# A change to a kernel

A Trainium2 kernel in Tile for eight cores. Each change is traced through the code before it is run; then its result is given, and at the end why.

## The inputs

From the reference program:

~~~python
kernel_name = 'mk_rec_standalone_d1_rec_9885f0'
~~~

The reference program's inputs, by name, type and shape, before any split over the cores:

~~~text
r_inputs: bfloat16 [4096, 201, 64]
L0_rec_att_bn_gamma: bfloat16 [192]
L0_rec_att_bn_beta: bfloat16 [192]
L0_rec_att_bn_mean: bfloat16 [192]
L0_rec_att_bn_var: bfloat16 [192]
L0_rec_att_W1: bfloat16 [192, 128]
L0_rec_att_b1: bfloat16 [128]
L0_rec_att_W2: bfloat16 [128, 64]
L0_rec_att_b2: bfloat16 [64]
L0_rec_att_W3: bfloat16 [64, 1]
L0_rec_att_b3: bfloat16 [1]
L0_rec_din_bn_gamma: bfloat16 [128]
L0_rec_din_bn_beta: bfloat16 [128]
L0_rec_din_bn_mean: bfloat16 [128]
L0_rec_din_bn_var: bfloat16 [128]
L0_rec_din_W1: bfloat16 [128, 200]
L0_rec_din_b1: bfloat16 [200]
L0_rec_din_W2: bfloat16 [200, 80]
L0_rec_din_b2: bfloat16 [80]
L0_rec_f_W: bfloat16 [80, 1]
L0_rec_f_b: bfloat16 [1]
~~~

## The kernel

This version passes the check below.

~~~python
from contextlib import ExitStack
import concourse.tile as tile
from concourse import bass, mybir
from concourse import dve_ops
BF = mybir.dt.bfloat16
F32 = mybir.dt.float32
ALU = mybir.AluOpType
ACTF = mybir.ActivationFunctionType
ENG = mybir.EngineType
NB = 512
BLK = 32
NBLK = NB // BLK
SL = 50
IB = 25
NI = NBLK * IB
CH = 4
NCH = NI // CH
G = 2
EPS = 0.001
SLOPE = 0.0003
XTB = 7
WARM = 6
BIG = 3.4028234663852886e38
def input_shard_spec():
    return {"r_inputs": (("core_a", "core_b", "hbm"), None, None)}
def col(v):
    return v.rearrange("(p o) -> p o", o=1)
def kernel(tc, ins, outs):
    nc = tc.nc
    x = ins["r_inputs"]
    P = {k[len("L0_rec_"):]: v for k, v in ins.items() if k != "r_inputs"}
    out = outs[0]
    with ExitStack() as es:
        es.enter_context(nc.allow_non_contiguous_dma(reason="small parameter vectors"))
        es.enter_context(nc.allow_low_precision(reason="bf16 activations"))
        cst = es.enter_context(tc.sbuf_pool(name="cst", bufs=1))
        xnp = es.enter_context(tc.sbuf_pool(name="xn", bufs=9))
        xtp = es.enter_context(tc.sbuf_pool(name="xt", bufs=5))
        h1p = es.enter_context(tc.sbuf_pool(name="h1", bufs=3))
        h2p = es.enter_context(tc.sbuf_pool(name="h2", bufs=11))
        xcp = es.enter_context(tc.sbuf_pool(name="xc", bufs=2))
        aip = es.enter_context(tc.sbuf_pool(name="ai", bufs=2))
        map_ = es.enter_context(tc.sbuf_pool(name="ma", bufs=2))
        psp = es.enter_context(tc.psum_pool(name="psp", bufs=1))
        pa = [psp.tile([128, 512], F32, name=f"pa{r}") for r in range(2)]
        pb = psp.tile([128, 2, 512], F32, name="pb")
        p2 = [psp.tile([128, 512], F32, name=f"p2{q}") for q in range(2)]
        zw = psp.tile([128, 512], F32, name="zw")
        px = psp.tile([128, 512], F32, name="px")
        es.enter_context(tc.manual_schedule(engines={ENG.PE, ENG.Activation, ENG.DVE, ENG.Pool}))
        xn, xt = [None] * NBLK, [None] * NBLK
        def xsrc(k):
            return x[k * BLK:(k + 1) * BLK, 0:200, :].rearrange("b (j s) d -> b j (s d)", j=4)
        def load(k):
            xn[k] = xnp.tile([128, SL * 64], BF, name="xn")
            nc.sync.dma_start(out=xn[k][:], in_=xsrc(k))
        def flip(k):
            if k in cut:
                xt[k] = []
                for a, b in ((0, cut[k]), (cut[k], IB)):
                    xt[k].append(cst.tile([128, b - a, 128], BF, name=f"xt{k}_{a}"))
                    nc.sync.dma_start_transpose(out=xt[k][-1][:], in_=xn[k][:, a * 128:b * 128])
                return
            xt[k] = xtp.tile([128, IB, 128], BF, name="xt")
            nc.sync.dma_start_transpose(out=xt[k][:], in_=xn[k][:])
        def row(v):
            return v.rearrange("(o p) -> o p", o=1)
        def twice(v):
            return v.unsqueeze(0).to_broadcast([2] + list(v.shape))
        cut = {1: 11, 2: 10, 3: 13}
        cuts = [0, 8, 16, IB]
        pieces = list(zip(cuts, cuts[1:]))
        xn0 = [cst.tile([128, b - a, 128], BF, name=f"xn0{a}") for a, b in pieces]
        xt0 = [cst.tile([128, b - a, 128], BF, name=f"xt0{a}") for a, b in pieces]
        def load0(q):
            a, b = pieces[q]
            nc.sync.dma_start(out=xn0[q][:].rearrange("p i q -> p (i q)"), in_=xsrc(0)[:, :, a * 128:b * 128])
        vgv = cst.tile([2, 192], BF, name="vgv")
        vbm = cst.tile([2, 192], BF, name="vbm")
        w1 = cst.tile([128, 3, 128], BF, name="w1")
        news = cst.tile([128, 4, 64], BF, name="news")
        w2 = cst.tile([128, 64], BF, name="w2")
        b2 = cst.tile([128, 1], BF, name="b2")
        nc.scalar.dma_start(out=vgv[1:2, :], in_=row(P["att_bn_var"]))
        nc.gpsimd.dma_start(out=vgv[0:1, :], in_=row(P["att_bn_gamma"]))
        b1z = cst.tile([1, 128], BF, name="b1z")
        load0(0)
        for r in range(2):
            (nc.scalar if r else nc.sync).dma_start(out=w1[r * 64:(r + 1) * 64],
                                                    in_=P["att_W1"].rearrange("(c p) h -> p c h", p=64))
        nc.gpsimd.dma_start(out=vbm[0:1, :], in_=row(P["att_bn_beta"]))
        nc.gpsimd.dma_start(out=vbm[1:2, :], in_=row(P["att_bn_mean"]))
        nc.sync.dma_start(out=news[:], in_=x[:, 200, :].rearrange("(n p) d -> p n d", p=128))
        load0(1)
        load0(2)
        nc.scalar.dma_start(out=w2[:], in_=P["att_W2"][:, :])
        nc.scalar.preload_act_table_set("sigmoid_and_others")
        def fetch(k):
            for n in (k, k + 1) if k == 1 else (k + 1,):
                if n < NBLK:
                    load(n)
            flip(k)
        for k in range(1, XTB - 1):
            fetch(k)
        ident = cst.tile([128, 128], BF, name="ident")
        nc.vector.memset(ident[:], 1.0)
        nc.gpsimd.affine_select(out=ident[:], in_=ident[:], compare_op=ALU.is_equal, fill=0.0, base=0,
                                pattern=[[-1, 128]], channel_multiplier=1)
        nc.gpsimd.dma_start(out=b1z[:], in_=row(P["att_b1"]))
        half = cst.tile([128, 3], F32, name="half")
        nc.vector.memset(half[:], -0.5)
        mask = cst.tile([128, BLK], BF, name="mask")
        nc.vector.memset(mask[:], 1.0)
        newst = cst.tile([65, NB], BF, name="newst")
        nc.vector.memset(newst[64:65, :], 1.0)
        mask1 = cst.tile([1, BLK], BF, name="mask1")
        nc.vector.memset(mask1[:], 1.0)
        warm = cst.tile([128, 512], BF, name="warm")
        nc.vector.memset(warm[:], 0.0)
        for _ in range(WARM):
            nc.tensor.matmul(p2[1][:], warm[:, 0:128], warm[:], start=True, stop=True)
        def flip0(q, i, bank, j):
            nc.tensor.transpose(bank[:].bitcast(BF)[:, j * 128:(j + 1) * 128], xn0[q][:, i, :], ident[:])
        pv = zw[:, 0:64].bitcast(BF)
        av = [cst.tile([128, 3, 2], F32, name=f"av{q}") for q in range(2)]
        def columns(v, q):
            for c in range(3):
                for r in range(2):
                    nc.tensor.transpose(pv[r * 64:(r + 1) * 64, 6 * q + 2 * c:6 * q + 2 * c + 2],
                                        v[:, c * 64:(c + 1) * 64], ident[0:2, 0:2])
            nc.vector.tensor_copy(out=av[q][:], in_=pv[:, 6 * q:6 * q + 6].rearrange("p (c q) -> p c q", q=2))
        columns(vgv, 0)
        ve = cst.tile([128, 3], F32, name="ve")
        nc.vector.tensor_scalar(out=ve[:], in0=av[0][:, :, 1], scalar1=EPS, scalar2=None, op0=ALU.add)
        rs_ = [cst.tile([128, 2], F32, name="rs0"), cst.tile([128, 1], F32, name="rs1")]
        nc.gpsimd.tensor_tensor(out=rs_[0][:], in0=ve[:, 0:2], in1=half[:, 0:2], op=ALU.pow)
        nc.gpsimd.tensor_tensor(out=rs_[1][:], in0=ve[:, 2:3], in1=half[:, 2:3], op=ALU.pow)
        for i in range(8):
            flip0(0, i, px, i)
        nc.scalar.copy(out=xt0[0][:], in_=px[:].bitcast(BF).rearrange("p (i q) -> p i q", q=128))
        wg = cst.tile([128, 2, 128], F32, name="wg")
        for c in (1, 0):
            nc.vector.tensor_scalar(out=wg[:, c, :], in0=w1[:, c, :], scalar1=av[0][:, c, 0:1], scalar2=None,
                                    op0=ALU.mult)
        columns(vbm, 1)
        pn = p2[0][0:64, 0:256].bitcast(BF)
        for n in range(4):
            nc.tensor.transpose(pn[:, n * 128:(n + 1) * 128], news[:, n, :], ident[:])
        nc.scalar.copy(out=newst[0:64, 0:NB], in_=pn)
        for i in range(8):
            flip0(1, i, p2[1], i)
        nc.scalar.copy(out=xt0[1][:], in_=p2[1][:].bitcast(BF).rearrange("p (i q) -> p i q", q=128))
        tb = cst.tile([128, 128], F32, name="tb")
        nc.vector.tensor_scalar(out=tb[:], in0=wg[:, 1, :], scalar1=rs_[0][:, 1:2], scalar2=None, op0=ALU.mult)
        aw = cst.tile([128, 128], BF, name="aw")
        nc.vector.scalar_tensor_tensor(out=aw[:], in0=wg[:, 0, :], scalar=rs_[0][:, 0:1], in1=tb[:],
                                       op0=ALU.mult, op1=ALU.subtract)
        sc = cst.tile([64, 3], F32, name="sc")
        nc.vector.tensor_mul(out=sc[:, 0:2], in0=rs_[0][0:64, :], in1=av[0][0:64, 0:2, 0])
        nc.vector.tensor_mul(out=sc[:, 2:3], in0=rs_[1][0:64, :], in1=av[0][0:64, 2:3, 0])
        bw = cst.tile([65, 128], BF, name="bw")
        sh = cst.tile([64, 3], F32, name="sh")
        shb = cst.tile([64, 3], BF, name="shb")
        nc.vector.tensor_mul(out=sh[:], in0=sc[:], in1=av[1][0:64, :, 1])
        nc.vector.tensor_sub(out=shb[:], in0=av[1][0:64, :, 0], in1=sh[:])
        nc.vector.scalar_tensor_tensor(out=bw[0:64, :], in0=w1[0:64, 2, :], scalar=sc[:, 2:3], in1=tb[0:64, :],
                                       op0=ALU.mult, op1=ALU.add)
        i64 = cst.tile([128, 64], BF, name="i64")
        nc.gpsimd.tensor_add(out=i64[:], in0=ident[:, 0:64], in1=ident[:, 64:128])
        ind = [cst.tile([128, CH, 32, 4], BF, name=f"ind{q}") for q in range(2)]
        def indicator(q):
            for i in range(CH):
                nc.gpsimd.tensor_copy(out=ind[q][:, i, :, :],
                                      in_=i64[:, q * 32:(q + 1) * 32].unsqueeze(2).to_broadcast([128, 32, 4]))
        indicator(0)
        w3 = cst.tile([128, 1], BF, name="w3")
        b3 = cst.tile([128, 1], BF, name="b3")
        for r in range(2):
            nc.gpsimd.dma_start(out=b2[r * 64:(r + 1) * 64, :], in_=col(P["att_b2"]))
        for r in range(2):
            nc.gpsimd.dma_start(out=w3[r * 64:(r + 1) * 64, :], in_=P["att_W3"][:, :])
        nc.gpsimd.dma_start(out=b3[:], in_=P["att_b3"].rearrange("(o q) -> o q", o=1).to_broadcast([128, 1]))
        b2f = cst.tile([128, 1], F32, name="b2f")
        nc.gpsimd.tensor_copy(out=b2f[:], in_=b2[:])
        nc.gpsimd.affine_select(out=mask[:], in_=mask[:], compare_op=ALU.is_ge, fill=0.0, base=0,
                                pattern=[[-4, BLK]], channel_multiplier=1)
        nc.gpsimd.affine_select(out=mask[:], in_=mask[:], compare_op=ALU.is_ge, fill=0.0, base=3,
                                pattern=[[4, BLK]], channel_multiplier=-1)
        CCG = ((0, 1), (1, 4), (4, 10), (10, 16))
        ccx = [cst.tile([128, b - a, BLK * 4], F32, name=f"ccx{a}") for a, b in CCG]
        CEG = ((0, 1), (1, 4), (4, 8))
        ce = [cst.tile([128, b - a, 128], BF, name=f"ce{a}") for a, b in CEG]
        ccs = cst.tile([128, 12 * BLK], F32, name="ccs")
        pc = zw
        def cc_of(k):
            q = [q for q, (a, b) in enumerate(CCG) if a <= k < b][0]
            return ccx[q][:, k - CCG[q][0], :]
        def batch_part(second):
            for c in range(3):
                nc.tensor.matmul(pc[:, 0:BLK], w1[0:64, c, :], shb[:, c:c + 1].to_broadcast([64, BLK]),
                                 start=c == 0, stop=False)
            nc.tensor.matmul(pc[:, 0:BLK], b1z[:], mask1[:], start=False, stop=False)
            nc.tensor.matmul(pc[:, 0:BLK], bw[0:64, :], newst[0:64, 0:BLK], start=False, stop=True)
            for c in range(3):
                nc.tensor.matmul(p2[0][64:65, 256:384], shb[:, c:c + 1], w1[0:64, c, :], start=c == 0, stop=False)
            nc.tensor.matmul(p2[0][64:65, 256:384], mask1[:, 0:1], b1z[:], start=False, stop=True)
            spread(0, nc.vector.tensor_copy)
            nc.vector.tensor_copy(out=bw[64:65, :], in_=p2[0][64:65, 256:384])
            second()
        def batch_rest():
            nc.tensor.matmul(pc[:], bw[:], newst[:, 0:NB], start=True, stop=True)
        def spread(q, copy):
            a, b = CCG[q]
            copy(out=ccx[q][:].rearrange("h k (b j) -> h (k b) j", j=4),
                 in_=pc[:, a * BLK:b * BLK].unsqueeze(2).to_broadcast([128, (b - a) * BLK, 4]))
        def ce_of(k):
            q = [q for q, (a, b) in enumerate(CEG) if a <= k // 2 < b][0]
            return ce[q][:, k // 2 - CEG[q][0], :]
        def by_rows(q):
            for g in range(*CEG[q]):
                for r in range(2):
                    nc.tensor.matmul(px[r * 64:(r + 1) * 64, g % 4 * 128:(g % 4 + 1) * 128],
                                     newst[:, g * 64:(g + 1) * 64], bw[:], start=True, stop=True)
        def keep_rows(q, copy):
            a, b = CEG[q]
            copy(out=ce[q][:].rearrange("p k h -> p (k h)"), in_=px[:, a % 4 * 128:a % 4 * 128 + (b - a) * 128])
        dv = cst.tile([64, 4, 2], BF, name="dv")
        d1 = cst.tile([64, 2, 200], BF, name="d1")
        db1 = cst.tile([65, 200], BF, name="db1")
        d2 = cst.tile([101, 2, 80], BF, name="d2")
        fw = cst.tile([80, 1], BF, name="fw")
        fb = cst.tile([1, 1], BF, name="fb")
        dvv = cst.tile([64, 2], F32, name="dvv")
        dsc = cst.tile([64, 2], F32, name="dsc")
        dsh = cst.tile([64, 2], F32, name="dsh")
        dshb = cst.tile([64, 2], BF, name="dshb")
        du = cst.tile([128, 200], BF, name="du")
        dn = cst.tile([65, 200], BF, name="dn")
        a1 = cst.tile([101, 2, NB], BF, name="a1")
        s1 = cst.tile([100, 2, NB], BF, name="s1")
        a2 = cst.tile([80, NB], BF, name="a2")
        s2 = cst.tile([80, NB], BF, name="s2")
        y = cst.tile([1, NB], BF, name="y")
        gp = nc.gpsimd
        def head_load0():
            for q, n in enumerate(("gamma", "beta", "mean", "var")):
                gp.dma_start(out=dv[:, q, :], in_=P["din_bn_" + n].rearrange("(c p) -> p c", p=64))
            gp.dma_start(out=d1[:], in_=P["din_W1"].rearrange("(c p) h -> p c h", p=64))
        def head_load1():
            gp.dma_start(out=db1[64:65, :], in_=row(P["din_b1"]))
            gp.dma_start(out=d2[0:100], in_=P["din_W2"].rearrange("(c p) h -> p c h", p=100))
            gp.dma_start(out=d2[100:101, 0, :], in_=row(P["din_b2"]))
            gp.dma_start(out=fw[:], in_=P["f_W"][:, :])
            gp.dma_start(out=fb[:], in_=col(P["f_b"]))
        def head_fold0():
            gp.tensor_scalar(out=dvv[:], in0=dv[:, 3, :], scalar1=EPS, scalar2=1.0, op0=ALU.add, op1=ALU.mult)
            gp.tensor_tensor(out=dsc[:], in0=dvv[:], in1=half[0:64, 0:2], op=ALU.pow)
            gp.tensor_mul(out=dsc[:], in0=dsc[:], in1=dv[:, 0, :])
            gp.tensor_mul(out=dsh[:], in0=dsc[:], in1=dv[:, 2, :])
            gp.tensor_sub(out=dshb[:], in0=dv[:, 1, :], in1=dsh[:])
            gp.tensor_scalar(out=du[0:64, :], in0=d1[:, 0, :], scalar1=dsc[:, 0:1], scalar2=1.0,
                            op0=ALU.mult, op1=ALU.mult)
            gp.dma_start(out=du[64:128, :], in_=du[0:64, :])
        def head_fold1():
            gp.tensor_scalar(out=dn[0:64, :], in0=d1[:, 1, :], scalar1=dsc[:, 1:2], scalar2=1.0,
                            op0=ALU.mult, op1=ALU.mult)
            gp.memset(a1[:, 0, :], 1.0)
        turns = {2: head_load0, 3: head_load1, 5: head_fold0, 6: head_fold1}
        def head_bias():
            for c in range(2):
                nc.tensor.matmul(px[64:65, 64:264], dshb[:, c:c + 1], d1[:, c, :], start=c == 0, stop=c == 1)
            nc.vector.tensor_add(out=dn[64:65, :], in0=px[64:65, 64:264], in1=db1[64:65, :])
        class Head:
            def __init__(self, lo, hi, banks):
                self.s, n = slice(lo, hi), hi - lo
                self.z1 = [banks[m][0:100, 0:n] for m in range(2)]
                self.z2, self.z3 = banks[2][0:80, 0:n], banks[3][0:1, lo:hi]
            def news(self, m):
                nc.tensor.matmul(self.z1[m], dn[:, m * 100:(m + 1) * 100], newst[:, self.s], start=True, stop=False)
            def user(self, m):
                nc.tensor.matmul(self.z1[m], du[:, m * 100:(m + 1) * 100], ust[:, self.s], start=False, stop=True)
            def scale(self, z, t, scalar):
                if scalar:
                    nc.scalar.mul(out=t, in_=z, mul=SLOPE)
                else:
                    nc.vector.tensor_scalar(out=t, in0=z, scalar1=SLOPE, scalar2=None, op0=ALU.mult)
            def scale1(self, m, scalar=True):
                self.scale(self.z1[m], s1[0:100, m, self.s], scalar)
            def leaky1(self, m):
                nc.vector.tensor_tensor(out=a1[0:100, m, self.s], in0=self.z1[m], in1=s1[0:100, m, self.s], op=ALU.max)
            def layer2(self, m):
                p = 100 if m else 101
                nc.tensor.matmul(self.z2, d2[0:p, m, :], a1[0:p, m, self.s], start=m == 0, stop=m == 1)
            def scale2(self, scalar):
                self.scale(self.z2, s2[:, self.s], scalar)
            def leaky2(self):
                nc.vector.tensor_tensor(out=a2[:, self.s], in0=self.z2, in1=s2[:, self.s], op=ALU.max)
            def layer3(self):
                nc.tensor.matmul(self.z3, fw[:], a2[:, self.s], start=True, stop=True)
        ust = cst.tile([128, NB], BF, name="ust")
        h1s, h2s, mas, ais = {}, {}, {}, {}
        def xt_ap(k, rs, i, n):
            if k in cut:
                q = i >= cut[k]
                return xt[k][q][rs, i - q * cut[k]:i - q * cut[k] + n, :]
            if k:
                return xt[k][rs, i:i + n, :]
            q = [q for q, (a, b) in enumerate(pieces) if a <= i < b][0]
            return xt0[q][rs, i - cuts[q]:i - cuts[q] + n, :]
        def xn_ap(k, i, r):
            o = i * 128 + r * 64
            if k:
                return xn[k][:, o:o + 64]
            q = [q for q, (a, b) in enumerate(pieces) if a <= i < b][0]
            return xn0[q][:, i - cuts[q], r * 64:(r + 1) * 64]
        def segs(c):
            i = c * CH
            while i < (c + 1) * CH:
                k = i // IB
                e = min((c + 1) * CH, (k + 1) * IB)
                yield k, i - k * IB, e - i, i - c * CH
                i = e
        def row_tile(bank, c, r, open_=False):
            rs = slice(r * 64, (r + 1) * 64)
            for k, i0, n, o in segs(c):
                nc.tensor.matmul(bank[:, o * 128:(o + n) * 128], aw[rs, :], xt_ap(k, rs, i0, n),
                                 start=o == 0, stop=not open_, skip_group_check=True)
        def batch_tile(c, r):
            rs = slice(r * 64, (r + 1) * 64)
            for k, i0, n, o in segs(c):
                nc.tensor.matmul(pa[r][:, o * 128:(o + n) * 128], ce_of(k)[rs, :], ind[k % 2][rs, 0:n, :, :],
                                 start=False, stop=True, skip_group_check=True)
        crossed = {}
        def cross(c):
            if c < NCH and len(list(segs(c))) > 1:
                crossed[c] = xcp.tile([128, CH, 128], F32, name="xc")
                for k, i0, n, o in segs(c):
                    nc.gpsimd.tensor_copy(out=crossed[c][:, o:o + n, :],
                                          in_=cc_of(k).unsqueeze(1).to_broadcast([128, n, 128]))
        def addrelu(o_ap, i_ap, c):
            if c in crossed:
                nc.vector.custom_op(dve_ops.TENSOR_ADD_SAT, out=o_ap, in0=i_ap,
                                    in1=crossed[c][:].rearrange("p i q -> p (i q)"), s0=BIG, s1=0.0)
                return
            for k, i0, n, o in segs(c):
                sl = slice(o * 128, (o + n) * 128)
                nc.vector.custom_op(
                    dve_ops.TENSOR_ADD_SAT,
                    out=o_ap[:, sl].rearrange("p (i q) -> p i q", q=128),
                    in0=i_ap[:, sl].rearrange("p (i q) -> p i q", q=128),
                    in1=cc_of(k).unsqueeze(1).to_broadcast([128, n, 128]), s0=BIG, s1=0.0)
        def l1(n, lim, between=None, behind=None):
            a, b = n * G, n * G + 1
            e = 0 if copied == n or zp[1] < zp[0] else 1 if zp[0] < zp[1] else 1 - n % 2
            row_tile(pa[e], a, e, between is None)
            row_tile(pa[1 - e], a, 1 - e)
            ha = [h1p.tile([128, 512], BF, name=f"ha{r}") for r in range(2)]
            hb = h1p.tile([128, 2, 512], BF, name="hb")
            h1s[a] = [h[:] for h in ha]
            h1s[b] = [hb[:, r, :] for r in range(2)]
            if between is None:
                batch_tile(a, e)
                gates(1 - e, lim, 16)
                row_tile(pb[:, 1 - e, :], b, 1 - e)
                row_tile(pb[:, e, :], b, e)
            else:
                between(lambda: [row_tile(pb[:, r, :], b, r) for r in range(2)])
                behind()
            relu = lambda: nc.scalar.activation(out=ha[e][:], in_=pa[e][:], func=ACTF.Relu)
            if between is not None:
                addrelu(ha[e][:], pa[e][:], a)
            elif n == NR - 1:
                relu()
                gates(e, lim, IB)
            else:
                gates(e, lim, 4 if lim * CH - zp[e] < 14 else 10)
                relu()
            addrelu(ha[1 - e][:], pa[1 - e][:], a)
            ss = list(segs(b))
            if len(ss) == 1:
                nc.vector.custom_op(
                    dve_ops.TENSOR_ADD_SAT,
                    out=hb[:].rearrange("p r (i q) -> p (r i) q", q=128),
                    in0=pb[:].rearrange("p r (i q) -> p (r i) q", q=128),
                    in1=cc_of(ss[0][0]).unsqueeze(1).to_broadcast([128, 2 * CH, 128]), s0=BIG, s1=0.0)
            elif b in crossed:
                nc.vector.custom_op(
                    dve_ops.TENSOR_ADD_SAT, out=hb[:], in0=pb[:],
                    in1=crossed[b][:].rearrange("p i q -> p (i q)").unsqueeze(1).to_broadcast([128, 2, 512]),
                    s0=BIG, s1=0.0)
            else:
                for r in range(2):
                    addrelu(hb[:, r, :], pb[:, r, :], b)
        def l2(c, bank=None, dve=False):
            bank = bank or p2[c % 2]
            for r in range(2):
                nc.tensor.matmul(bank[r * 64:(r + 1) * 64, :], w2[:], h1s[c][r], start=True, stop=True)
            h2s[c] = h2p.tile([128, CH * 128], BF, name="h2")
            if dve:
                nc.vector.tensor_scalar(out=h2s[c][:], in0=bank[:], scalar1=b2f[:, 0:1], scalar2=0.0,
                                        op0=ALU.add, op1=ALU.max)
            else:
                nc.scalar.activation(out=h2s[c][:], in_=bank[:], func=ACTF.Relu, bias=b2[:, 0:1])
        def gate(k, *parts, lo=0, hi=IB):
            if lo == 0:
                ais[k], mas[k] = aip.tile([128, IB, 2], F32, name="ai"), {}
            o = k % 2 * 32
            for r in range(2):
                nc.scalar.activation(out=ais[k][:, lo:hi, r], in_=(zw, px)[r][:, o + lo:o + hi], func=ACTF.Sigmoid,
                                     bias=b3[:, 0:1])
            for p in parts:
                spread_gate(k, *p)
        def spread_gate(k, lo, hi, v):
            n, a = hi - lo, ais[k]
            m = map_.tile([128, n, 2, BLK], BF, name="ma" if n == IB else f"ma{lo}_{n}")
            v.tensor_tensor(out=m[:].rearrange("p i r b -> p (i r) b"),
                            in0=mask[:].unsqueeze(1).to_broadcast([128, 2 * n, BLK]),
                            in1=a[:, lo:hi, :].rearrange("p i r -> p (i r)").unsqueeze(2)
                            .to_broadcast([128, 2 * n, BLK]), op=ALU.mult)
            for i in range(lo, hi):
                mas[k][i] = m[:, i - lo, :, :]
        def l3(gi, r):
            k, i = divmod(gi, IB)
            c, o = divmod(gi, CH)
            rs = slice(r * 64, (r + 1) * 64)
            zo = k % 2 * 32 + i
            nc.tensor.matmul((zw, px)[r][:, zo:zo + 1], h2s[c][rs, o * 128:(o + 1) * 128], w3[rs, :],
                             start=gi == 0 or r == 1, stop=True, skip_group_check=True)
        def wsum(k, i, n=None):
            n = i if n is None else n
            acc = zw[:, 64:64 + BLK] if k < NBLK - 2 else pb[:, 1, k % 2 * BLK:(k % 2 + 1) * BLK]
            for r in range(2):
                nc.tensor.matmul(acc[r * 64:(r + 1) * 64, :], xn_ap(k, i, r), mas[k][i][:, r, :],
                                 start=n == 0, stop=n == IB - 1, skip_group_check=True)
            if n == IB - 1 and k < NBLK - 2:
                nc.vector.tensor_copy(out=ust[:, k * BLK:(k + 1) * BLK], in_=zw[:, 64:64 + BLK])
        zp = [0, 0]
        biased = False
        copied = 0
        wp = 0
        ready = {}
        flipped = XTB - 1
        last = (NBLK - 1) * IB
        NR = NCH // G
        def gates(r, lim, most):
            for _ in range(most):
                z = zp[r]
                if rnd in ready.values() and rnd < NR:
                    return
                if z >= min(lim * CH, NI) or (z % IB == 0 and z >= 2 * IB and wp <= (z // IB - 2) * IB):
                    return
                l3(z, r)
                zp[r] += 1
                if zp[r] % IB == 0 and zp[r] < NI:
                    if zp[1 - r] >= zp[r]:
                        k = zp[r] // IB - 1
                        if k == NBLK - 2:
                            gate(k, (0, 21, nc.gpsimd))
                        else:
                            gate(k, (0, IB, nc.gpsimd))
                        ready[k] = rnd
                        turns.get(k, lambda: None)()
                        return
        def sums(most):
            nonlocal wp, copied
            for _ in range(most):
                if wp >= last or ready.get(wp // IB, rnd) + 1 >= rnd:
                    return
                wsum(*divmod(wp, IB))
                wp += 1
                if wp % IB == 0:
                    copied = rnd + 1
                    return
        for rnd in range(NR):
            g = rnd * G
            while flipped < min(NBLK, (g * CH) // IB + XTB):
                fetch(flipped)
                flipped += 1
            if rnd == 0:
                def between(second):
                    batch_part(second)
                    by_rows(0)
                    keep_rows(0, nc.scalar.copy)
                    indicator(1)
                    for i in range(8):
                        flip0(2, i, p2[0], i)
                def behind():
                    flip0(2, 8, p2[1], 0)
                    batch_rest()
                l1(0, 0, between, behind)
                nc.scalar.copy(out=xt0[2][:, 0:8, :], in_=p2[0][:].bitcast(BF).rearrange("p (i q) -> p i q", q=128))
                nc.scalar.copy(out=xt0[2][:, 8, :], in_=p2[1][:].bitcast(BF)[:, 0:128])
                continue
            if rnd > 4:
                for c in range(g + 3 * G, g + 4 * G):
                    cross(c)
            l1(rnd, g - 2 * G if rnd > 3 else 0)
            if rnd == 1:
                spread(1, nc.scalar.copy)
            if rnd == 2:
                nc.scalar.copy(out=ccs[:], in_=pc[:, 4 * BLK:])
                for q, (a, b) in enumerate(((4, 10), (10, 16))):
                    nc.gpsimd.tensor_copy(out=ccx[q + 2][:].rearrange("h k (b j) -> h (k b) j", j=4),
                                          in_=ccs[:, (a - 4) * BLK:(b - 4) * BLK].unsqueeze(2)
                                          .to_broadcast([128, (b - a) * BLK, 4]))
            if rnd in (2, 3):
                by_rows(rnd - 1)
                keep_rows(rnd - 1, nc.scalar.copy)
            for c in range(g - G, g):
                l2(c)
            w0 = wp
            sums(10)
            if 7 in ready and wp == w0 and not biased:
                head_bias()
                biased = True
        rnd = NR + 3
        MAIN = (NBLK - 2) * BLK
        A, V = nc.scalar, nc.vector
        head = Head(0, MAIN, [p2[0], p2[1], px, pb[:, 0, :]])
        rest = Head(MAIN, NB, [pa[0], pa[1], p2[0], pb[:, 0, :]])
        assert NBLK - 2 in ready and biased
        while wp < MAIN // BLK * IB:
            sums(IB)
        l2(NCH - 2, pa[0], True)
        l2(NCH - 1, pa[1], True)
        spread_gate(NBLK - 2, 21, IB, V)
        head.news(0)
        head.user(0)
        head.scale1(0)
        for _ in range(IB):
            for r in range(2):
                gates(r, NCH - 2, 1)
        t = zp[0] - last
        head.leaky1(0)
        gate(NBLK - 1, (0, 8, nc.gpsimd), (8, t, V), hi=t)
        head.news(1)
        head.user(1)
        for _ in range(IB):
            for r in range(2):
                gates(r, NCH, 1)
        assert zp == [NI, NI]
        gate(NBLK - 1, (t, t + 5, V), (t + 5, IB, nc.gpsimd), lo=t)
        head.scale1(1)
        head.leaky1(1)
        sums(IB)
        assert wp == last
        rest.news(0)
        rest.news(1)
        for i in range(IB):
            wsum(NBLK - 1, (*range(8, t), *range(8), *range(t, IB))[i], i)
        V.tensor_copy(out=ust[:, MAIN:NB], in_=pb[:, 1, 0:2 * BLK])
        head.layer2(0)
        rest.user(0)
        rest.user(1)
        rest.scale1(1)
        rest.scale1(0, False)
        rest.leaky1(0)
        rest.leaky1(1)
        head.layer2(1)
        rest.layer2(0)
        rest.layer2(1)
        head.scale2(True)
        rest.scale2(False)
        head.leaky2()
        rest.leaky2()
        head.layer3()
        rest.layer3()
        A.activation(out=y[:], in_=pb[0:1, 0, :], func=ACTF.Sigmoid, bias=fb[:, 0:1])
        every = cst.tile([1, 8, NB], BF, name="every")
        with tc.collective(replica_groups=[list(range(8))], shared_outs=[every[:]], sems=1) as co:
            (recv,) = co.sems
            inc = co.remote_dma_broadcast_einops(every[:], y[:], remote_sem=recv, repeat="R p f -> S p R f")
            co.wait_inc(recv, inc, acquire=[every[:]])
        nc.sync.dma_start(out=out[:, :].rearrange("(p f) o -> p (f o)", p=1), in_=every[:].rearrange("p r f -> p (r f)"))
~~~

## The check

Each version is built for the chip and then run in the instruction-level simulator with its race detector on. The run must end, and the outputs must be finite and agree with the reference within bounds. A version can fail by a data race, a semaphore race, a deadlock, NaN or inf, wrong values, a read of memory that it has not written, or a refusal by the build. The simulator fills memory that was never written with NaN and refuses most reads of bytes that still belong to an earlier tile. Tile gives a tile its slot at its first write; tiles of one tag take their slots in the order in which the code first writes them, while other ready work may be reordered; a deadlock over slots is found when the kernel is built. The race detector takes semaphore waits and drains, with what follows from them, as order. Queue order serves between TensorE's matmuls and transposes, except in the row-tile case below; on another engine it does not order a compute instruction's write after an earlier compute instruction's read, whatever the distance. It also counts as data races, when nothing orders them, two engines on one PSUM bank and 32-partition quadrant, reads included; two matmuls from different row tiles of one tiling mode into one bank and quadrant; and two Pool instructions in which different Q7 cores both read or both write the same 16 partitions, the cores being counted from each operand's start partition. A wait on an engine's compute instruction covers its earlier compute instructions. Most reads of SBUF or PSUM bytes last written under another tensor's name are refused, padding included.

## Change 1, to the kernel above

~~~diff
--- before.py
+++ after.py
@@ -71,7 +71,8 @@
         cuts = [0, 8, 16, IB]
         pieces = list(zip(cuts, cuts[1:]))
         xn0 = [cst.tile([128, b - a, 128], BF, name=f"xn0{a}") for a, b in pieces]
-        xt0 = [cst.tile([128, b - a, 128], BF, name=f"xt0{a}") for a, b in pieces]
+        xt00 = [cst.tile([128, 4, 128], BF, name=f"xt00_{i}") for i in range(2)]
+        xt0 = [None if a == 0 else cst.tile([128, b - a, 128], BF, name=f"xt0{a}") for a, b in pieces]
         def load0(q):
             a, b = pieces[q]
             nc.sync.dma_start(out=xn0[q][:].rearrange("p i q -> p (i q)"), in_=xsrc(0)[:, :, a * 128:b * 128])
@@ -130,14 +131,15 @@
                                         v[:, c * 64:(c + 1) * 64], ident[0:2, 0:2])
             nc.vector.tensor_copy(out=av[q][:], in_=pv[:, 6 * q:6 * q + 6].rearrange("p (c q) -> p c q", q=2))
         columns(vgv, 0)
-        ve = cst.tile([128, 3], F32, name="ve")
-        nc.vector.tensor_scalar(out=ve[:], in0=av[0][:, :, 1], scalar1=EPS, scalar2=None, op0=ALU.add)
         rs_ = [cst.tile([128, 2], F32, name="rs0"), cst.tile([128, 1], F32, name="rs1")]
-        nc.gpsimd.tensor_tensor(out=rs_[0][:], in0=ve[:, 0:2], in1=half[:, 0:2], op=ALU.pow)
-        nc.gpsimd.tensor_tensor(out=rs_[1][:], in0=ve[:, 2:3], in1=half[:, 2:3], op=ALU.pow)
+        for q, (a, b) in enumerate(((0, 2), (2, 3))):
+            nc.gpsimd.tensor_scalar(out=rs_[q][:], in0=av[0][:, a:b, 1], scalar1=EPS, scalar2=-0.5, op0=ALU.add,
+                                    op1=ALU.pow)
         for i in range(8):
             flip0(0, i, px, i)
-        nc.scalar.copy(out=xt0[0][:], in_=px[:].bitcast(BF).rearrange("p (i q) -> p i q", q=128))
+        for i in (0, 4):
+            nc.scalar.copy(out=xt00[i // 4][:], in_=px[:].bitcast(BF)[:, i * 128:(i + 4) * 128]
+                           .rearrange("p (i q) -> p i q", q=128))
         wg = cst.tile([128, 2, 128], F32, name="wg")
         for c in (1, 0):
             nc.vector.tensor_scalar(out=wg[:, c, :], in0=w1[:, c, :], scalar1=av[0][:, c, 0:1], scalar2=None,
@@ -305,6 +307,8 @@
                 return xt[k][q][rs, i - q * cut[k]:i - q * cut[k] + n, :]
             if k:
                 return xt[k][rs, i:i + n, :]
+            if i < 8:
+                return xt00[i // 4][rs, i % 4:i % 4 + n, :]
             q = [q for q, (a, b) in enumerate(pieces) if a <= i < b][0]
             return xt0[q][rs, i - cuts[q]:i - cuts[q] + n, :]
         def xn_ap(k, i, r):
~~~

### Trace

1. The diff, in order.
 - Tile list: `xt0[0]` ([128, 8, 128] BF) becomes `None`; `xt00_0` and `xt00_1`, each [128, 4, 128] BF, join pool `cst`.
 - Statistics: `ve` and its DVE add go; the two Pool `tensor_tensor` pow calls become two Pool `tensor_scalar` calls (add EPS, pow -0.5), reading `av[0]` and writing `rs_[0]`, `rs_[1]`.
 - Evacuation of bank `px`: one ACT copy of 1024 bf16 columns becomes two of 512.
 - `xt_ap`: for k = 0 and i < 8 it returns `xt00[i // 4][rs, i % 4:i % 4 + n, :]`.

2. Names and space. `cst` has bufs=1, so a repeated name would share a slot. The surviving `xt0` list has a = 8 and 16, giving `xt08` and `xt016`; cut tiles are `xt1_0`, `xt1_11` and so on. `xt00_0` and `xt00_1` meet none of these. The bytes are 2 × 4 × 128 × 2 = 2048 per partition, equal to the old 8 × 128 × 2 = 2048, and `ve` gives back its slot. Space does not grow.

3. Does anything still use `xt0[0]`, now `None`? The named uses are `xt0[1]` (copy from `p2[1]`), `xt0[2]` (two copies in round 0) and the return in `xt_ap`. That return is reached with k = 0 only for i >= 8, where the search over pieces (0,8), (8,16), (16,25) gives q = 1 or 2. The `None` entry is never indexed.

4. Can a request straddle the two halves? `segs(c)` for c = 0 yields (0, 0, 4, 0): `xt00[0][rs, 0:4]`. For c = 1 it yields (0, 4, 4, 0): 4 // 4 = 1, 4 % 4 = 0, so `xt00[1][rs, 0:4]`. For c = 2, i = 8 and the old path with `cuts[1]` = 8 gives 0:4. For c = 6 the segments are (0, 24, 1, 0) and (1, 0, 3, 1); the first goes to `xt0[2]` index 8, the second into the cut tiles, where `if k in cut` is tested first. The new branch stands after `if k:`, so only block 0 enters it. The indices hold.

5. Contents of the halves. `flip0(0, i, px, i)` writes bf16 columns i·128 to (i+1)·128 of `px[:].bitcast(BF)`, which is 1024 columns wide. For i = 0 the copy takes 0:512, the flips 0 to 3; for i = 4 it takes 512:1024, the flips 4 to 7. Each rearranges to [128, 4, 128], the shape of its destination. Both halves are completely written under the names that `row_tile` reads, on all 128 partitions.

6. Could the split leave the `px` bank exposed? PE writes all eight transposes before either copy in program order, and both copies read written bytes; Tile derives the waits. The next writer of `px` is `by_rows(0)`, fp32 columns 0:128, overlapping bytes of the first copy only. The second copy reads other columns of the same bank and quadrants, which would be a collision according to the Trainium skill's PSUM page if unordered. `by_rows(0)` reads `newst`, whose rows 0 to 63 come from `nc.scalar.copy(out=newst[0:64, 0:NB], in_=pn)`, an ACT instruction after both px copies. A wait on that one covers the earlier ACT reads, besides Tile's own bank tracking. No exposed pair remains.

7. Does the matmul of round 0 see both halves? `l1(0, ...)` issues `row_tile(pa[e], 0, ...)` on `xt00[0]` and `row_tile(pb[:, r, :], 1, r)` on `xt00[1]`. Each tile has one writer, an ACT copy earlier in the code, so each read gets a dependence on its own copy. The row-tile order and the banks of these matmuls are unchanged by the diff.

8. The Pool statistics, first the shapes. q = 0: `av[0][:, 0:2, 1]` is [128, 2] with step 2, into `rs_[0]` [128, 2]. q = 1: `av[0][:, 2:3, 1]` is [128, 1], into `rs_[1]` [128, 1]. Index 1 of the last axis is row 1 of `vgv`, filled from `att_bn_var`; the removed `ve` read the same index. The value is (var + 0.001) to the power -0.5, what `half` = -0.5 gave. Same number, with both operations in fp32.

9. Is the new operand legal? `av[q]` is an SBUF tile in F32, written by the DVE copy out of `pv`, so Pool touches no PSUM. `head_fold0` already runs a Pool `tensor_scalar` with two immediates, and pow already runs on Pool as a tensor_tensor operation. The combination of an immediate pow as op1 on Pool is new in the printed code; the Trainium skill does not say whether it is refused. Nothing printed forbids it, and pow is an ordinary ALU op of the same enum. This remains the residual doubt.

10. Order around the removed instruction. `ve` used to carry DVE to Pool; now Pool depends directly on the DVE copy that writes `av[0]`, a RAW edge that Tile tracks. The readers of `rs_` are DVE (`tb`, `aw`, `sc`), whose RAW edges on Pool remain. `half` stays allocated and memset, and is still read by `head_fold0`; its DVE memset precedes the `av[0]` copy, so even that early wait covers it. `av[0]` is written only once (`columns(vbm, 1)` writes `av[1]`), so the new Pool read creates no WAR.

11. Pool against Pool. Both new instructions start at partition 0 for input and output, so each Q7 core keeps to its own 16 partitions. Their neighbours are the DMA of `b1z` before and `i64` after, which starts at partition 0 too and shares no bytes with `rs_`. The two new ones write different tiles and do not read each other's output. No cross-core pair arises.

12. Can a cycle form? Pool waits on DVE's `av[0]` copy, which waits on PE transposes of `vgv`, which need the earlier DMAs and `ident` from the earlier Pool `affine_select`. DVE next does `wg`, which needs no Pool result, and then reaches `tb`. Every edge points backward in program order.

13. Weighing. Indexing, contents, bank order and dependencies all close. The riskiest new access is the second px copy against `by_rows(0)`, closed by the later ACT write of `newst`. The only remaining uncertainty is acceptance of the immediate pow on Pool, which no printed line contradicts. The forecast is a pass.

Verdict before the run: it passes the check (chance of passing: 86 in 100).

### Result

The version was refused by the build.

~~~text
AssertionError: tensor_scalar on nc.gpsimd: op0=add and op1=pow must each be one of bypass, add, subtract, mult, max, min, is_equal, is_gt, is_ge, is_le, is_lt, the Pool engine's TENSOR_SCALAR op set (neuron-cc: NCC_IXCG966 "Instruction engine check failed (Pool)"; a bit-vector op pair is a Vector-engine-only form there, NCC_IBIR766). not_equal and the bit-vector ops run on nc.vector.tensor_scalar; divide, pow, mod and abs_max on neither engine's tensor_scalar
~~~

## Trying a fix

Step 10 saw that the removed add fed Pool and step 9 left the immediate pow on Pool as the residual doubt; that is the fault. The message rejects op0=add with op1=pow in tensor_scalar on nc.gpsimd, and pow on either engine's tensor_scalar. The add through ve and the two tensor_tensor pow calls with half must return; the px split stays.

~~~diff
--- before.py
+++ after.py
@@ -133,7 +133,9 @@
         columns(vgv, 0)
         rs_ = [cst.tile([128, 2], F32, name="rs0"), cst.tile([128, 1], F32, name="rs1")]
+        ve = [cst.tile([128, 2], F32, name="ve0"), cst.tile([128, 1], F32, name="ve1")]
         for q, (a, b) in enumerate(((0, 2), (2, 3))):
-            nc.gpsimd.tensor_scalar(out=rs_[q][:], in0=av[0][:, a:b, 1], scalar1=EPS, scalar2=-0.5, op0=ALU.add,
-                                    op1=ALU.pow)
+            nc.gpsimd.tensor_scalar(out=ve[q][:], in0=av[0][:, a:b, 1], scalar1=EPS, scalar2=1.0, op0=ALU.add,
+                                    op1=ALU.mult)
+            nc.gpsimd.tensor_tensor(out=rs_[q][:], in0=ve[q][:], in1=half[:, a:b], op=ALU.pow)
         for i in range(8):
             flip0(0, i, px, i)
~~~

Each Pool tensor_scalar now pairs add with mult, both in the message's list and already used by head_fold0, and pow returns to the tensor_tensor form that the passing kernel ran. The statistics stay on Pool, in two parts. Two small tiles, ve0 and ve1, take slots in cst, so a tight space total is the new risk. All operands start at partition 0, so each Q7 core reads only what it wrote. The px split, never run so far, could hide a second fault. Chance of passing: 87 in 100.

The patched version passed the check.

The run confirms that the build accepts add with mult and the separate pow; it tests the `px` split only together with them, and nothing was run on a chip. The patch cures the fault. EPS stays off DVE, but the single-instruction form is given up. "each Q7 core reads only what it wrote" is false: DVE wrote `av[0]` and `half`.

## Why change 1 failed

The rule is that an engine's `tensor_scalar` has its own op set, and an op in the shared enum need not belong to it. The set stands in the build's message, which bars this op from the Vector engine's form too, so a move there would not help. Before the change the power was a `tensor_tensor` with the tile `half` as exponent, an instruction form that the build had accepted.

On a chip. The build refuses this version, so no program exists and nothing reaches a chip.

The trace in hindsight. Step 9 went wrong. It met the right instruction, noted that "The combination of an immediate pow as op1 on Pool is new in the printed code", and then set against this "Nothing printed forbids it, and pow is an ordinary ALU op of the same enum." Membership of `ALU` was taken as a sign that every instruction form has the op.

The printed code gave a warning: `head_fold0` uses `tensor_scalar` with add and mult for EPS, then a separate `tensor_tensor` with `op=ALU.pow` against `half[0:64, 0:2]`. A tile filled with -0.5 and used as an exponent suggests that the immediate form was unavailable. That is a hint; the op set itself stands only in the message. The patched version follows the same two-instruction pattern. Step 13 left the matter as a small doubt.

Step 6 says that `by_rows(0)` overlaps "the first copy only"; fp32 columns 0:128 are bf16 columns 0:256, inside 0:512, so that holds. The copy split that it cleared is in the patched version, which passed.

To carry over. When a change moves an ALU op such as pow to another instruction form or another engine, check that op against that instruction's own op set on that engine; its use in another form or on another engine proves nothing.
